# A change to a kernel

A Trainium2 kernel in Tile for eight cores. Each change is traced through the code before it is run; then its result is given, and at the end why.

## The reference

~~~python
import numpy as np
import jax
import jax.numpy as jnp
def _softmax(x, axis=-1):
    return jax.nn.softmax(x, axis=axis)
def _gelu(x):
    return jax.nn.gelu(x, approximate=True)
def _silu(x):
    return jax.nn.silu(x)
def _sigmoid(x):
    return jax.nn.sigmoid(x)
def _layernorm(x, axis=-1, eps=1e-05):
    m = jnp.mean(x, axis=axis, keepdims=True)
    v = jnp.var(x, axis=axis, keepdims=True)
    return (x - m) / jnp.sqrt(v + eps)
def _scatter_add(tgt, idx, src, axis=0):
    return tgt.at[idx].add(src)
def _segment_sum(src, seg, n):
    return jax.ops.segment_sum(src, seg, n)
kernel_name = 'mk_prb_d1_jaxref_r8_21286a'
def setup_float32(seed: int=0):
    np.random.seed(seed)
    _w = jnp.asarray
    def _L0_attn_setup():
        import jax, jax.numpy as jnp
        import numpy as np
        import math
        N_HEAD = 16
        N_EMBD = 128
        HEAD_DIM = N_EMBD // N_HEAD
        ROPE_BASE = 10000.0
        def _rope_cos_sin(T, dh, dtype):
            inv_freq = 1.0 / ROPE_BASE ** (jnp.arange(0, dh, 2, dtype=jnp.float32) / dh)
            freqs = jnp.arange(T, dtype=jnp.float32)[:, None] * inv_freq[None, :]
            cos = jnp.repeat(jnp.cos(freqs), 2, axis=-1).astype(dtype)
            sin = jnp.repeat(jnp.sin(freqs), 2, axis=-1).astype(dtype)
            return (cos, sin)
        def _apply_rope(x, cos, sin):
            x_even = x[..., ::2]
            x_odd = x[..., 1::2]
            x_rot = jnp.stack((-x_odd, x_even), axis=-1).reshape(x.shape)
            return x * cos + x_rot * sin
        key = jax.random.key(0)
        k1, k2, k3 = jax.random.split(key, 3)
        B, T, C = (2, 256, N_EMBD)
        x = jax.random.normal(k1, (B, T, C), dtype=jnp.float32)
        Wqkv = jax.random.normal(k2, (C, 3 * C), dtype=jnp.float32) * (1.0 / math.sqrt(C))
        Wproj = jax.random.normal(k3, (C, C), dtype=jnp.float32) * (1.0 / math.sqrt(C))
        return {'x': x, 'Wqkv': Wqkv, 'Wproj': Wproj}
    _L0_attn_in = _L0_attn_setup()
    def _L0_ffn_setup():
        import jax, jax.numpy as jnp
        import numpy as np
        B, T, D = (2, 256, 128)
        DCD = 512
        RET = 128
        NEXP = 512
        NKEYS = 64
        H = 4
        KPH = 8
        key = jax.random.key(0)
        ks = jax.random.split(key, 10)
        s = lambda k, shape, scale: jax.random.normal(k, shape, jnp.float32) * scale
        return {'hidden_states': jax.random.normal(ks[0], (B, T, D), jnp.float32), 'Wg': s(ks[1], (D, DCD), 0.02), 'bg': jnp.zeros((DCD,), jnp.float32), 'Wu': s(ks[2], (D, DCD), 0.02), 'bu': jnp.zeros((DCD,), jnp.float32), 'Wd': s(ks[3], (DCD, D), 0.02), 'bd': jnp.zeros((D,), jnp.float32), 'Wq': s(ks[4], (D, RET * H), 0.02), 'keys': s(ks[5], (H, NKEYS, 2, RET // 2), 0.02), 'down_embed': s(ks[6], (NEXP, D), 0.02), 'up_embed': s(ks[7], (NEXP, D), 0.02)}
    _L0_ffn_in = _L0_ffn_setup()
    _d = {'L0_attn_x': _L0_attn_in['x'], 'L0_attn_Wqkv': _L0_attn_in['Wqkv'], 'L0_attn_Wproj': _L0_attn_in['Wproj'], 'L0_ffn_Wg': _L0_ffn_in['Wg'], 'L0_ffn_bg': _L0_ffn_in['bg'], 'L0_ffn_Wu': _L0_ffn_in['Wu'], 'L0_ffn_bu': _L0_ffn_in['bu'], 'L0_ffn_Wd': _L0_ffn_in['Wd'], 'L0_ffn_bd': _L0_ffn_in['bd'], 'L0_ffn_Wq': _L0_ffn_in['Wq'], 'L0_ffn_keys': _L0_ffn_in['keys'], 'L0_ffn_down_embed': _L0_ffn_in['down_embed'], 'L0_ffn_up_embed': _L0_ffn_in['up_embed']}
    _x0 = _d['L0_attn_x']
    _d['L0_attn_x'] = jax.random.normal(jax.random.fold_in(jax.random.key(0), 1), (4, 1024, 128), dtype=_x0.dtype)
    del _x0
    return _d
def reference_float32(L0_attn_x, L0_attn_Wqkv, L0_attn_Wproj, L0_ffn_Wg, L0_ffn_bg, L0_ffn_Wu, L0_ffn_bu, L0_ffn_Wd, L0_ffn_bd, L0_ffn_Wq, L0_ffn_keys, L0_ffn_down_embed, L0_ffn_up_embed):
    def _L0_attn_ref(x, Wqkv, Wproj):
        import jax, jax.numpy as jnp
        import numpy as np
        import math
        N_HEAD = 16
        N_EMBD = 128
        HEAD_DIM = N_EMBD // N_HEAD
        ROPE_BASE = 10000.0
        def _rope_cos_sin(T, dh, dtype):
            inv_freq = 1.0 / ROPE_BASE ** (jnp.arange(0, dh, 2, dtype=jnp.float32) / dh)
            freqs = jnp.arange(T, dtype=jnp.float32)[:, None] * inv_freq[None, :]
            cos = jnp.repeat(jnp.cos(freqs), 2, axis=-1).astype(dtype)
            sin = jnp.repeat(jnp.sin(freqs), 2, axis=-1).astype(dtype)
            return (cos, sin)
        def _apply_rope(x, cos, sin):
            x_even = x[..., ::2]
            x_odd = x[..., 1::2]
            x_rot = jnp.stack((-x_odd, x_even), axis=-1).reshape(x.shape)
            return x * cos + x_rot * sin
        B, T, C = x.shape
        H, Dh = (N_HEAD, HEAD_DIM)
        qkv = x @ Wqkv
        q, k, v = jnp.split(qkv, 3, axis=-1)
        Q = q.reshape(B, T, H, Dh).transpose(0, 2, 1, 3)
        K = k.reshape(B, T, H, Dh).transpose(0, 2, 1, 3)
        V = v.reshape(B, T, H, Dh).transpose(0, 2, 1, 3)
        cos, sin = _rope_cos_sin(T, Dh, x.dtype)
        Q = _apply_rope(Q, cos, sin)
        K = _apply_rope(K, cos, sin)
        scores = jnp.einsum('bhqd,bhkd->bhqk', Q, K) / math.sqrt(Dh)
        causal = jnp.tril(jnp.ones((T, T), dtype=bool))
        scores = jnp.where(causal, scores, jnp.finfo(scores.dtype).min)
        attn = jax.nn.softmax(scores, axis=-1)
        y = jnp.einsum('bhqk,bhkd->bhqd', attn, V)
        y = y.transpose(0, 2, 1, 3).reshape(B, T, C)
        return y @ Wproj
    def _L0_ffn_ref(hidden_states, Wg, bg, Wu, bu, Wd, bd, Wq, keys, down_embed, up_embed):
        import jax, jax.numpy as jnp
        import numpy as np
        B, T, D = (2, 256, 128)
        DCD = 512
        RET = 128
        NEXP = 512
        NKEYS = 64
        H = 4
        KPH = 8
        b, t, d = hidden_states.shape
        q = (hidden_states @ Wq).reshape(b, t, 2, H, RET // 2)
        sim = jnp.einsum('btphn,hkpn->pbthk', q, keys)
        sc, ix = jax.lax.top_k(sim, KPH)
        sx, sy = (sc[0], sc[1])
        ixx, ixy = (ix[0], ix[1])
        all_sc = (sx[..., :, None] + sy[..., None, :]).reshape(b, t, H, KPH * KPH)
        all_ix = (ixx[..., :, None] * NKEYS + ixy[..., None, :]).reshape(b, t, H, KPH * KPH)
        scores, pk = jax.lax.top_k(all_sc, KPH)
        idx = jnp.take_along_axis(all_ix, pk, axis=-1)
        de = down_embed[idx]
        ue = up_embed[idx]
        w = jnp.einsum('btd,bthkd->bthk', hidden_states, de)
        w = jax.nn.silu(w) * jax.nn.softmax(scores, axis=-1)
        experts_states = jnp.einsum('bthk,bthkd->btd', w, ue)
        mlp = jax.nn.silu(hidden_states @ Wg + bg) * (hidden_states @ Wu + bu) @ Wd + bd
        return mlp + experts_states
    x = L0_attn_x
    xn = _layernorm(x, axis=-1)
    x = x + _L0_attn_ref(xn, L0_attn_Wqkv, L0_attn_Wproj) + _L0_ffn_ref(xn, L0_ffn_Wg, L0_ffn_bg, L0_ffn_Wu, L0_ffn_bu, L0_ffn_Wd, L0_ffn_bd, L0_ffn_Wq, L0_ffn_keys, L0_ffn_down_embed, L0_ffn_up_embed)
    return x
_drawn_inputs = setup_float32
def setup_float32(seed=0):
    import zlib
    import numpy as np
    out = dict(_drawn_inputs(seed))
    spreads = {'L0_ffn_bg': (0.0, 0.8), 'L0_ffn_bu': (0.0, 0.8), 'L0_ffn_bd': (0.0, 0.1)}
    factors = {'L0_ffn_Wg': 4.415,
     'L0_ffn_Wu': 4.352,
     'L0_ffn_Wd': 3.952,
     'L0_ffn_Wq': 8.0,
     'L0_ffn_keys': 8.0,
     'L0_ffn_down_embed': 7.042,
     'L0_ffn_up_embed': 7.631}
    for name, (base, spread) in spreads.items():
        noise = np.random.default_rng([zlib.crc32(name.encode()), seed]).standard_normal(out[name].shape)
        drawn = base * np.exp(spread * noise) if base else spread * noise
        out[name] = jnp.asarray(drawn.astype(out[name].dtype))
    for name, factor in factors.items():
        out[name] = (out[name] * factor).astype(out[name].dtype)
    return out
def setup_inputs():
    return {k: jnp.asarray(v).astype(jnp.bfloat16) for k, v in setup_float32(0).items()}
def reference(**inputs):
    out = reference_float32(**{k: v.astype(jnp.float32) for k, v in inputs.items()})
    return jax.tree.map(lambda v: v.astype(jnp.bfloat16), out)
~~~

## The kernel

This version passes the check below. Parts that the changes do not touch are left out, as marked.

~~~python
import numpy as np
import ml_dtypes
import concourse.bass as bass
import concourse.tile as tile
from concourse import mybir
BF = mybir.dt.bfloat16
F32 = mybir.dt.float32
I32 = mybir.dt.int32
ALU = mybir.AluOpType
ACTF = mybir.ActivationFunctionType
AX = mybir.AxisListType
ET = mybir.EngineType
NH, DH, C = 16, 8, 128
T = 1024
NKT = 8
SCALE = 1.0 / float(np.sqrt(8.0))
LIMIT = 75.0 * float(np.sqrt(8.0))
ORDER = """
rm0 ht0 r0:V qab se0 ht2 q2 ht3 se2 ka1 q1 g1 se3 g2 k11 sg1 kab ht1 qr sg2 g0 k02 g3 qz3:P se1 um2 k01 sg3 vm1
qz0:V sg0 vm0 k0 etab um3 u2 qz1:P sc0 u3 sc1 v0:A v1:V rm1 ex0 kb1 r1:V qz2:P k12 e0m0 ex1 sc2 gds0:V e0v0 sc3
ex2 k1:P e0m1 pv0_0 pv1_0 ex3 e0v1 pv1_1 sc4 e0p0:P ysl0 pv2_0 xb:P e10 pv2_1 sc5 ex4 pr0:V gds1:P um1 e0p1:V
p80 ex5 pv0_1 sc6 u1 e0m2 ex6 t0a0:V sc7 z0 um0 t0b0 rz0 t0c0 e11 exn0:P u0 sc8 ex7 E03:P pv6_0 pv6_1 pv3_0
t0d0 pv4_0 pv5_0 e0v2 pv3_1 pv5_1 ex8 pv4_1 pr1:P sc9 pv7_0 pv7_1 E01:P ex9 sc10 thr0 p81 e0p2:P t1b0 pv8_0 W03
E00:P ex10 sc11 z1 pv8_1 t1c0:V pv9_0 rz1 e12 W01 pv9_1 E02:P sc12 ex11 t0a1:V W00 pr2:P e0m3 ex12 sc13 t0b1
W02 ex13 e0v3 sc14 wr0 ex14 sc15 pv13_0 pv13_1 pv11_0 pv11_1 t0c1 ex15 pv12_0 p82 e0p3:P sc16 gT0 t0d1 ex16
exn1:V z2 sc17 thr1 E11:P rz2 A0 pv12_1 pv15_0 pv15_1 pv10_0 ex17 pv10_1 gds2:V sc18 E10:P t1b1 W11 pv16_0
pv16_1 ex18 pv14_0 sc19 t1c1:V po0 E12:P W10 ex19 sc20 ffn0 gdn exn2:P E13:P W12 ex20 sc21 gdv t2a0 E22:P e13
pv19_0 thr2 sc22 W13 ex21 pv18_0 t2b0 pr3:P pv18_1 gdp W22 ex22 pv20_0 sc23 wr1 p83 E23:P flag sc24 z3 ex23 gT1
rz3 E21:P W23 pv20_1 pv17_0 pv17_1 ex24 pv19_1 sc25 A1 exn3:P pv14_1 E20:P ex25 t0a2:V sc26 thr3 t0b2 po1 W21
E33:P ex26 sc27 W20 pv24_0 pv24_1 E30:P pv22_0 ex27 pv25_0 ffn1 sc28 W33 t2a1 pv25_1 pv26_0 wr2 ex28 pv26_1
t2b1 sc29 W30 E31:P gT2 ex29 t0c2 sc30 t0d2 E32:P pv28_0 A2 pv22_1 pv23_0 pv21_0 ex30 pv21_1 sc31 W31 pv29_0
t1b2 pv27_0 ex31 W32 pv27_1 sc32 po2 wr3 t1c2:A ex32 sc33 ffn2 pv30_0 pv30_1 pv31_0 t2a2 pv31_1 ex33 pv23_1
t2b2 sc34 pv32_0 gT3 ex34 sc35 A3 pv33_0 pv33_1 pv32_1 ex35 pv28_1 pv34_0 pv34_1 po3 pv35_0 pv35_1 ffn3 pv29_1
t0a3:A gd_if t0b3 t0c3 t0d3 t1a3 t1b3 t1c3:V t2a3 t2b3 sendA sendB
"""
def input_shard_spec():
    return {"L0_attn_x": (("core_a", "core_b"), None, None)}
def _tables():
    bf = ml_dtypes.bfloat16
    hm = (np.arange(128)[:, None] // DH == np.arange(NH)[None, :]).astype(np.float32)
    hm8 = (np.arange(128)[:, None] % 64 // DH == np.arange(8)[None, :]).astype(np.float32)
    cmask = np.where(np.arange(128)[:, None] <= 2 * np.arange(64)[None, :] + 1, 0.0, -30000.0).astype(np.float32)
    con = np.concatenate([np.eye(128, dtype=np.float32), hm, hm8, cmask], axis=1)
    inv = 1.0 / 10000.0 ** (np.arange(0, DH, 2, dtype=np.float32) / DH)
    fr = np.arange(T, dtype=np.float32)[None, :] * inv[:, None]
    cos = np.tile(np.repeat(np.cos(fr), 2, axis=0), (NH, 1))
    sin = np.tile(np.repeat(np.sin(fr), 2, axis=0), (NH, 1))
    rope = np.stack([cos, sin], axis=1)
    par = np.repeat(np.array([[0.0], [1.0]], np.float32), NH, axis=1)
    return con.astype(bf), rope.astype(bf), par.astype(bf)
def kernel(tc: tile.TileContext, ins: dict, outs: list) -> None:
    nc = tc.nc
# ... lines 53 to 57 left out
    eng = {ET.PE, ET.Activation, ET.DVE, ET.Pool, ET.SP}
    with (
        tc.sbuf_pool(name="const", bufs=1) as cp,
        tc.sbuf_pool(name="work", bufs=2) as wp,
        tc.sbuf_pool(name="pp", bufs=10) as ppool,
        tc.psum_pool(name="sc", bufs=2) as scp,
        tc.psum_pool(name="ya", bufs=2) as yap,
        tc.psum_pool(name="ms", bufs=2) as msp,
        tc.manual_schedule(engines=eng),
    ):
        x_sb = cp.tile([128, NKT, C], BF, name="x_sb")
        xv = ins["L0_attn_x"][0].rearrange("(p kt) c -> p kt c", kt=NKT)
        nc.sync.dma_start(out=x_sb[:, 0:4, :], in_=xv[:, 0:4, :])
        nc.scalar.dma_start(out=x_sb[:, 4:8, :], in_=xv[:, 4:8, :])
        con = cp.tile([128, 200 + NH], BF, name="con")
        nc.sync.dma_start(out=con[:], in_=con_d[:])
        ident = con[:, 0:128]
        hm = con[:, 128 : 128 + NH]
        hm8 = con[:, 128 + NH : 136 + NH]
        cmask = con[:, 136 + NH : 200 + NH]
        wqkv = cp.tile([128, 384], BF, name="wqkv")
        nc.sync.dma_start(out=wqkv[:], in_=ins["L0_attn_Wqkv"][:, :])
        down = cp.tile([128, 4, 128], BF, name="down")
        nc.sync.dma_start(out=down[:], in_=ins["L0_ffn_down_embed"].rearrange("(p a) d -> p a d", a=4))
        wq = cp.tile([128, 512], BF, name="wq")
        nc.sync.dma_start(out=wq[:], in_=ins["L0_ffn_Wq"][:, :])
        rope = cp.tile([128, 2, T], BF, name="rope")
        nc.sync.dma_start(out=rope[:], in_=rope_d[:])
        keys = cp.tile([128, 2, 128], BF, name="keys")
        nc.sync.dma_start(out=keys[:], in_=ins["L0_ffn_keys"].rearrange("h k p n -> (h k) (p n)").rearrange("(a r) f -> r a f", a=2))
        wg = cp.tile([128, 512], BF, name="wg")
        nc.sync.dma_start(out=wg[:], in_=ins["L0_ffn_Wg"][:, :])
        bgu = cp.tile([128, 8], BF, name="bgu")
        nc.sync.dma_start(out=bgu[:, 0:4], in_=ins["L0_ffn_bg"].rearrange("(p a) -> p a", a=4))
        nc.sync.dma_start(out=bgu[:, 4:8], in_=ins["L0_ffn_bu"].rearrange("(p a) -> p a", a=4))
        wu = cp.tile([128, 512], BF, name="wu")
        nc.sync.dma_start(out=wu[:], in_=ins["L0_ffn_Wu"][:, :])
        wd = cp.tile([128, 4, 128], BF, name="wd")
        nc.sync.dma_start(out=wd[:], in_=ins["L0_ffn_Wd"].rearrange("(p a) d -> p a d", a=4))
        up = cp.tile([128, 4, 128], BF, name="up")
        nc.sync.dma_start(out=up[:], in_=ins["L0_ffn_up_embed"].rearrange("(p a) d -> p a d", a=4))
        par_sp = nc.sync.partition_id() % 2
        par_act = nc.scalar.partition_id() % 2
        par_dve = nc.vector.partition_id() % 2
        parow = cp.tile([1, NH], BF, name="parow")
        nc.sync.dma_start(out=parow[:], in_=par_d[bass.ds(par_sp, 1)])
        xo = cp.tile([128, 4, C], BF, name="xo")
        xov = ins["L0_attn_x"][0].rearrange("(g p two) c -> two p g c", two=2, p=128)
        nc.sync.dma_start(out=xo[:], in_=xov[bass.ds(par_sp, 1)].rearrange("o p g c -> (o p) g c"))
        wproj = cp.tile([128, 128], BF, name="wproj")
        nc.sync.dma_start(out=wproj[:], in_=ins["L0_attn_Wproj"][:, :])
        bd = cp.tile([128, 128], BF, name="bd")
        nc.sync.dma_start(out=bd[:], in_=ins["L0_ffn_bd"][:].unsqueeze(0).to_broadcast([128, 128]))
        wz = cp.tile([128, 512], BF, name="wz")
        nc.gpsimd.memset(wz[:], 0.0)
        eps = cp.tile([128, 1], F32, name="eps")
        nc.gpsimd.memset(eps[:], 1e-5)
        xnT = cp.tile([128, T + 8], BF, name="xnT")
        nc.gpsimd.memset(xnT[:, 0:1], 0.0)
        vaug = cp.tile([128, NKT, NH, 9], BF, name="vaug")
        nc.gpsimd.memset(vaug[:, :, :, 8:9], 1.0)
        pz = [cp.tile([128, NH, 128], BF, name=f"pz{i}") for i in range(2)]
        ones = cp.tile([128, 128], BF, name="ones")
        nc.gpsimd.memset(ones[:], 1.0)
        wrot = cp.tile([128, 256], BF, name="wrot")
        hmx = cp.tile([128, 8, 128], BF, name="hmx")
        dact = cp.tile([128, 1], F32, name="dact")
        nc.scalar.activation(out=dact[:], in_=eps[:], func=ACTF.Sqrt)
        dummy = scp.tile([128, 512], F32, name="dummy", tag="sc")
        def heat(n):
            for _ in range(n):
                nc.tensor.matmul(dummy[:], lhsT=wz[:, 0:128], rhs=wz[:], start=True, stop=True)
        st = cp.tile([128, NKT, 6], F32, name="st")
        mv = cp.tile([128, NKT, 2], F32, name="mv")
        sd = cp.tile([128, NKT], F32, name="sd")
        rstd = cp.tile([128, NKT], F32, name="rstd")
        xn = cp.tile([128, NKT, C], BF, name="xn")
        downT = cp.tile([128, 4, 128], BF, name="downT")
        wqT = cp.tile([128, 4, 128], BF, name="wqT")
        keysT = cp.tile([128, 256], BF, name="keysT")
        wqs = cp.tile([128, 4, 128], BF, name="wqs")
        wqk = cp.tile([128, 512], BF, name="wqk")
        bcol = cp.tile([128, 8], F32, name="bcol")
        def bst(kt):
            nc.vector.bn_stats(out=st[:, kt, :], in_=x_sb[:, kt, :])
        def bag(kt):
            nc.vector.bn_aggr(out=mv[:, kt, :], in_=st[:, kt, :])
        def sq(hf):
            ks = slice(hf * 4, hf * 4 + 4)
            nc.scalar.activation(out=sd[:, ks], in_=mv[:, ks, 1], func=ACTF.Sqrt, bias=eps[:])
        def rcp(hf):
            ks = slice(hf * 4, hf * 4 + 4)
            nc.vector.reciprocal(out=rstd[:, ks], in_=sd[:, ks])
        def norm(kt, e):
            e.tensor_scalar(out=xn[:, kt, :], in0=x_sb[:, kt, :], scalar1=mv[:, kt, 0:1], scalar2=rstd[:, kt : kt + 1], op0=ALU.subtract, op1=ALU.mult)
        heat(6)
        wv2 = wqkv[:, 0:256].rearrange("p (i two) -> p i two", two=2)
        wr2 = wrot[:].rearrange("p (i two) -> p i two", two=2)
        nc.gpsimd.tensor_scalar(out=wr2[:, :, 0], in0=wv2[:, :, 1], scalar1=-1.0, scalar2=None, op0=ALU.mult)
        nc.gpsimd.tensor_copy(out=wr2[:, :, 1], in_=wv2[:, :, 0])
        for kt in range(4):
            bst(kt)
        for kt in range(4):
# ... lines 161 to 167 left out
        for kt in range(4, 8):
            bag(kt)
        norm(3, nc.gpsimd)
        pd = msp.tile([128, 4, 128], BF, name="pd", tag="ms")
# ... lines 172 to 186 left out
        pts = [yap.tile([128, 4, 128], BF, name="pt", tag="ya") for _ in range(2)]
        for kt in (0, 1, 2, 3):
            nc.tensor.transpose(out=pts[0][:, kt, :], in_=xn[:, kt, :], identity=ident)
        heat(1)
        for kt in (4, 5, 6, 7):
            nc.tensor.transpose(out=pts[1][:, kt % 4, :], in_=xn[:, kt, :], identity=ident)
        pk = msp.tile([128, 2, 128], BF, name="pk", tag="ms")
        for a in range(2):
            nc.tensor.transpose(out=pk[:, a, :], in_=keys[:, a, :], identity=ident)
        pw = scp.tile([128, 4, 128], BF, name="pw", tag="sc")
# ... lines 197 to 214 left out
        act = cp.tile([128, 4, 512], BF, name="act")
        se = cp.tile([128, 4, 512], BF, name="se")
        rq = rope[:].rearrange("c s (i two) -> c s i two", two=2)
        q1 = wp.tile([128, 512], BF, name="q1")
        q2 = wp.tile([128, 512], BF, name="q2")
        qr = cp.tile([128, 512], BF, name="qr")
        k1 = wp.tile([128, 1024], BF, name="k1")
        k2 = wp.tile([128, 1024], BF, name="k2")
        kT = cp.tile([128, T], BF, name="kT")
        qz = cp.tile([128, 8, 512], BF, name="qz")
# ... lines 225 to 228 left out
        def do_ht(c):
            ph = msp.tile([128, 512], F32, name="ph", tag="ms")
            nc.tensor.matmul(ph[:], lhsT=downT[:, c, :], rhs=xoT, start=True, stop=True)
            nc.scalar.activation(out=se[:, c, :], in_=ph[:], func=ACTF.Silu)
        def do_g(c):
            pg = msp.tile([128, 512], F32, name="pg", tag="ms")
            nc.tensor.matmul(pg[:], lhsT=wg4[:, c, :], rhs=xoT, start=True, stop=True)
            sg = cp.tile([128, 512], BF, name=f"sg{c}")
            nc.scalar.activation(out=sg[:], in_=pg[:], func=ACTF.Silu, bias=bcol[:, c : c + 1])
            sgs[c] = sg
        def u_mm(c):
            pus[c] = msp.tile([128, 512], F32, name="pu", tag="ms")
            nc.tensor.matmul(pus[c][:], lhsT=wu4[:, c, :], rhs=xoT, start=True, stop=True)
        def u_ev(c):
            nc.vector.scalar_tensor_tensor(out=act[:, c, :], in0=pus[c][:], scalar=bcol[:, 4 + c : 5 + c], in1=sgs[c][:], op0=ALU.add, op1=ALU.mult)
        def do_qz(g, e):
            s = slice(g * 128, g * 128 + 128)
            e.tensor_tensor(out=qz[:, :, s], in0=qr[:, s].unsqueeze(1).to_broadcast([128, 8, 128]), in1=hmx[:], op=ALU.mult)
        def k_mm(hf, ka, kb):
            s = slice(hf * 512, hf * 512 + 512)
            nc.tensor.matmul(ka, lhsT=wqkv[:, 128:256], rhs=xnT[:, s], start=True, stop=True)
            nc.tensor.matmul(kb, lhsT=wrot[:, 128:256], rhs=xnT[:, s], start=True, stop=True)
        def k_rope(hf, ka, kb):
            s = slice(hf * 512, hf * 512 + 512)
            nc.vector.tensor_tensor(out=k1[:, s], in0=ka, in1=rope[:, 0, s], op=ALU.mult)
            nc.vector.tensor_tensor(out=k2[:, s], in0=kb, in1=rope[:, 1, s], op=ALU.mult)
            nc.vector.tensor_tensor(out=kT[:, s], in0=k1[:, s], in1=k2[:, s], op=ALU.add)
        def v_mm(hf, pv):
            for j in range(4):
                kt = hf * 4 + j
                nc.tensor.matmul(pv[:, j, :, :].rearrange("p h d -> p (h d)"), lhsT=xnT[:, kt * 128 : kt * 128 + 128], rhs=wqkv[:, 256:384], start=True, stop=True)
        def v_ev(e, hf, pv):
            cpy(e, vaug[:, hf * 4 : hf * 4 + 4, :, 0:8], pv[:])
        xb = cp.tile([128, 4, C], F32, name="xb")
        def do_xb(e):
            e.tensor_tensor(out=xb[:], in0=xo[:], in1=bd[:].unsqueeze(1).to_broadcast([128, 4, 128]), op=ALU.add)
        ffn = cp.tile([128, 4, C], F32, name="ffn")
        S = [dict() for _ in range(4)]
        def xo_g(g):
            return xnT[:, g * 256 : g * 256 + 256].rearrange("c (i two) -> c i two", two=2)[:, :, 1]
        def e0(g):
            d = S[g]
            sim = msp.tile([128, 8, 64], F32, name="sim", tag="ms")
            nc.tensor.matmul(sim[:].rearrange("p a b -> p (a b)"), lhsT=xo_g(g), rhs=wqk[:], start=True, stop=True)
            d["sim"] = sim
        def e0v(g):
            d = S[g]
            sim = d["sim"]
            mx = cp.tile([128, 8, 8], F32, name=f"mx{g}")
            for i in range(8):
                nc.vector.max(out=mx[:, i, :], in_=sim[:, i, :])
            cen = cp.tile([128, 352], F32, name=f"cen{g}")
            mxb = mx[:, :, 0:1]
            nc.vector.tensor_tensor(out=cen[:, 0:256].rearrange("p (h k) -> p h k", h=4), in0=sim[:, 4:8, :], in1=mxb[:, 4:8].to_broadcast([128, 4, 64]), op=ALU.subtract)
            nc.vector.tensor_tensor(out=cen[:, 256:288].rearrange("p (h k) -> p h k", h=4), in0=sim[:, 0:4, 0:8], in1=mxb[:, 0:4].to_broadcast([128, 4, 8]), op=ALU.subtract)
            d["cen"], d["mx"] = cen, mx
        def e0p(e, g):
            mx, cen = S[g]["mx"], S[g]["cen"]
            e.tensor_tensor(out=cen[:, 288:352].rearrange("p (h k) -> p h k", h=8), in0=mx[:], in1=mx[:, :, 0:1].to_broadcast([128, 8, 8]), op=ALU.subtract)
        def e1(g):
            d = S[g]
            ex = cp.tile([128, 352], F32, name=f"ex{g}")
            nc.scalar.activation(out=ex[:], in_=d["cen"][:], func=ACTF.Exp)
            d["ey"] = ex[:, 0:256].rearrange("p (h k) -> p h k", h=4)
            d["e8"] = ex[:, 256:288].rearrange("p (h k) -> p h k", h=4)
            d["et"] = ex[:, 288:352].rearrange("p (h k) -> p h k", h=8)
        def e2a(e, g):
            d = S[g]
            pr = cp.tile([128, 4, 8, 8], F32, name=f"pr{g}")
            e.tensor_tensor(out=pr[:], in0=d["et"][:, 0:4, :].unsqueeze(3).to_broadcast([128, 4, 8, 8]), in1=d["et"][:, 4:8, :].unsqueeze(2).to_broadcast([128, 4, 8, 8]), op=ALU.mult)
            d["pr"] = pr
        def e2b(g):
            d = S[g]
            p8 = cp.tile([128, 4, 8], F32, name=f"p8{g}")
            for h in range(4):
                nc.vector.max(out=p8[:, h, :], in_=d["pr"][:, h, :, :].rearrange("p a b -> p (a b)"))
            d["p8"] = p8
        def e2c(g):
            d = S[g]
            z = cp.tile([128, 4], F32, name=f"z{g}")
            nc.vector.tensor_reduce(out=z[:], in_=d["p8"][:], axis=AX.X, op=ALU.add)
            d["z"] = z
        def e2d(g):
            d = S[g]
            rz = cp.tile([128, 4], F32, name=f"rz{g}")
            nc.vector.reciprocal(out=rz[:], in_=d["z"][:])
            d["rz"] = rz
        def e2e(e, g):
            d = S[g]
            exn = cp.tile([128, 4, 8], F32, name=f"exn{g}")
            e.tensor_tensor(out=exn[:], in0=d["e8"], in1=d["rz"][:].unsqueeze(2).to_broadcast([128, 4, 8]), op=ALU.mult)
            d["exn"] = exn
            d["E"] = cp.tile([128, 4, 8, 64], F32, name=f"E{g}")
            d["W"] = cp.tile([128, 4, 512], BF, name=f"W{g}")
            d["ws"] = cp.tile([128, 4], F32, name=f"ws{g}")
        def e2t(g):
            d = S[g]
            thr = cp.tile([128, 4], F32, name=f"thr{g}")
            nc.vector.scalar_tensor_tensor(out=thr[:], in0=d["p8"][:, :, 7], scalar=1.0 - 2.0**-20, in1=d["rz"][:], op0=ALU.mult, op1=ALU.mult)
            d["thr"] = thr
        def e3(e, g, h):
            d = S[g]
            e.tensor_tensor(out=d["E"][:, h], in0=d["ey"][:, h, :].unsqueeze(1).to_broadcast([128, 8, 64]), in1=d["exn"][:, h, :].unsqueeze(2).to_broadcast([128, 8, 64]), op=ALU.mult)
        def e4(g, h):
            d = S[g]
            e2_ = d["E"][:, h].rearrange("p a b -> p (a b)")
            nc.vector.scalar_tensor_tensor(out=d["W"][:, h, :], in0=e2_, scalar=d["thr"][:, h : h + 1], in1=e2_, op0=ALU.is_ge, op1=ALU.mult, accum_out=d["ws"][:, h : h + 1])
        def e4r(g):
            d = S[g]
            wt = cp.tile([128, 4], F32, name=f"wt{g}")
            nc.gpsimd.tensor_scalar(out=wt[:], in0=d["ws"][:], scalar1=-1.0, scalar2=1.0, op0=ALU.mult, op1=ALU.add)
            nc.gpsimd.tensor_tensor(out=d["W"][:, :, 511], in0=d["W"][:, :, 511], in1=wt[:], op=ALU.add)
        def e5(g):
            d = S[g]
            W4 = d["W"][:].rearrange("p h (m a) -> p h a m", a=4)
            gT = [msp.tile([128, 4, 64], F32, name="gT", tag="ms") for _ in range(2)]
            for c in range(4):
                for h in range(4):
                    for r in range(2):
                        rs_ = slice(r * 64, r * 64 + 64)
                        nc.tensor.matmul(gT[r][:, c, :], lhsT=W4[rs_, h, c, :], rhs=con[rs_, r * 64 : r * 64 + 64], start=(h == 0), stop=(h == 3))
            d["gT"] = gT
        def e5a(g):
            d = S[g]
            A = cp.tile([128, 4, 128], BF, name=f"A{g}")
            for r in range(2):
                o = g * 128 + r * 64
                nc.vector.tensor_tensor(out=A[:, :, r * 64 : r * 64 + 64], in0=d["gT"][r][:], in1=se[:, :, o : o + 64], op=ALU.mult)
            d["A"] = A
        def e6(g):
            d = S[g]
            tsl = slice(g * 128, g * 128 + 128)
            po = msp.tile([128, 128], F32, name="po", tag="ms")
            for c in range(4):
                nc.tensor.matmul(po[:], lhsT=act[:, c, tsl], rhs=wd[:, c, :], start=(c == 0), stop=False)
            for c in range(4):
                nc.tensor.matmul(po[:], lhsT=d["A"][:, c, :], rhs=up[:, c, :], start=False, stop=(c == 3))
            d["po"] = po
        def e6a(g):
            nc.vector.tensor_tensor(out=ffn[:, g, :], in0=S[g]["po"][:], in1=xb[:, g, :], op=ALU.add)
        ysl = cp.tile([128, 4, NH, DH], BF, name="ysl")
        flag = cp.tile([128, 1], I32, name="flag")
        G = {}
        sqk = cp.tile([128, T + 512], BF, name="sqk")
        def gd_pool():
            nc.gpsimd.memset(ysl[:, 3], 0.0)
        def gd_sq(e, i):
            if i < 2:
                src = kT[:, i * 512 : i * 512 + 512]
            else:
                src = qr[:]
            e.tensor_tensor(out=sqk[:, i * 512 : i * 512 + 512], in0=src, in1=src, op=ALU.mult)
        def gd_n():
            G["pn"] = msp.tile([128, 12, NH], F32, name="pn", tag="ms")
            for b in range(12):
                nc.tensor.matmul(G["pn"][:, b, :], lhsT=sqk[:, b * 128 : b * 128 + 128], rhs=hm, start=True, stop=True)
        def gd_v():
            mxn = cp.tile([128, 1], F32, name="mxn")
            nc.vector.tensor_reduce(out=mxn[:], in_=G["pn"][:].rearrange("p b h -> p (b h)"), axis=AX.X, op=ALU.max)
            vio = cp.tile([128, 1], BF, name="vio")
            nc.vector.tensor_scalar(out=vio[:], in0=mxn[:], scalar1=LIMIT, scalar2=None, op0=ALU.is_gt)
            G["vio"] = vio
        def gd_s():
            G["ps"] = msp.tile([128, 1], F32, name="ps", tag="ms")
            nc.tensor.matmul(G["ps"][:], lhsT=ones[:], rhs=G["vio"][:], start=True, stop=True)
        def gd_f():
            nc.vector.tensor_scalar(out=flag[:], in0=G["ps"][:], scalar1=0.5, scalar2=None, op0=ALU.is_gt)
        resA = cp.tile([128, 3, C], BF, name="resA")
        resB = cp.tile([128, C], BF, name="resB")
        def gd_if():
            rv = nc.values_load(flag[0:1, 0:1], engines=[ET.PE, ET.Activation, ET.DVE, ET.Pool, ET.SP], min_val=0, max_val=1)
            with tc.If(rv > 0):
                cm = cp.tile([128, 256], BF, name="cm")
                nc.gpsimd.memset(cm[:], 0.0)
                nc.gpsimd.affine_select(out=cm[:], in_=cm[:], pattern=[[-1, 256]], compare_op=ALU.is_ge, fill=-1e30, base=1, channel_multiplier=2)
                pad = cp.tile([1, NH], BF, name="pad")
                nc.gpsimd.tensor_scalar(out=pad[:], in0=parow[:], scalar1=1e30, scalar2=-1e30, op0=ALU.mult, op1=ALU.add)
                on1 = cp.tile([1, 128], BF, name="on1")
                nc.gpsimd.memset(on1[:], 1.0)
                with tc.For_i(0, NH, 1) as h:
                    qh = wp.tile([128, 4, 128], BF, name="qh")
                    nc.vector.tensor_tensor(out=qh[:], in0=qr[:].rearrange("c (g q) -> c g q", g=4), in1=con[:, bass.ds(h + 128, 1)].unsqueeze(2).to_broadcast([128, 4, 128]), op=ALU.mult)
                    for g in range(4):
                        n = 256 * (g + 1)
                        halves = [(a, min(512, n - a)) for a in range(0, n, 512)]
                        rm = wp.tile([128, 2], F32, name="rm")
                        sls = []
                        for i, (a, w) in enumerate(halves):
                            sl = msp.tile([128, 512], F32, name="sl", tag="ms")
                            last = a + w == n
                            nc.tensor.matmul(sl[:, 0:w], lhsT=qh[:, g, :], rhs=kT[:, a : a + w], start=True, stop=False, skip_group_check=True)
                            if last:
                                nc.tensor.matmul(sl[:, w - 256 : w], lhsT=ident, rhs=cm[:], start=False, stop=(a > 0), skip_group_check=True)
                            if a == 0:
                                nc.tensor.matmul(sl[:, 0:1], lhsT=on1[:], rhs=pad[:, 0:1], start=False, stop=True, skip_group_check=True)
                            nc.vector.tensor_reduce(out=rm[:, i : i + 1], in_=sl[:, 0:w], axis=AX.X, op=ALU.max)
                            sls.append(sl)
                        nm = wp.tile([128, 1], F32, name="nm")
                        nc.vector.tensor_reduce(out=nm[:], in_=rm[:, 0 : len(halves)], axis=AX.X, op=ALU.max)
                        nc.vector.tensor_scalar(out=nm[:], in0=nm[:], scalar1=-SCALE, scalar2=None, op0=ALU.mult)
                        pe = wp.tile([128, 1024], BF, name="pe")
                        for sl, (a, w) in zip(sls, halves):
                            nc.scalar.activation(out=pe[:, a : a + w], in_=sl[:, 0:w], func=ACTF.Exp, scale=SCALE, bias=nm[:])
                        pT = msp.tile([128, 8, 128], BF, name="pT", tag="ms")
                        for kt in range(2 * g + 2):
                            nc.tensor.transpose(out=pT[:, kt, :], in_=pe[:, kt * 128 : kt * 128 + 128], identity=ident)
                        pS = wp.tile([128, 8, 128], BF, name="pS")
                        nc.scalar.copy(out=pS[:, 0 : 2 * g + 2, :], in_=pT[:, 0 : 2 * g + 2, :])
                        py = msp.tile([128, 9], F32, name="py", tag="ms")
                        for kt in range(2 * g + 2):
                            nc.tensor.matmul(py[:], lhsT=pS[:, kt, :], rhs=vaug[:, kt, bass.ds(h, 1), :].rearrange("p o e -> p (o e)"), start=(kt == 0), stop=(kt == 2 * g + 1))
                        ry = wp.tile([128, 1], F32, name="ry")
                        nc.vector.reciprocal(out=ry[:], in_=py[:, 8:9])
                        nc.vector.tensor_scalar(out=ysl[:, g, bass.ds(h, 1), :].rearrange("p o e -> p (o e)"), in0=py[:, 0:8], scalar1=ry[:], scalar2=None, op0=ALU.mult)
                for g in range(3):
                    zT = msp.tile([128, 128], BF, name="zT", tag="ms")
                    nc.tensor.transpose(out=zT[:], in_=ysl[:, g].rearrange("p h d -> p (h d)"), identity=ident)
                    zS = wp.tile([128, 128], BF, name="zS")
                    nc.vector.tensor_copy(out=zS[:], in_=zT[:])
                    zf = msp.tile([128, 128], F32, name="zf", tag="ms")
                    nc.tensor.matmul(zf[:], lhsT=zS[:], rhs=wproj[:], start=True, stop=True)
                    nc.vector.tensor_tensor(out=resA[:, g, :], in0=zf[:], in1=ffn[:, g, :], op=ALU.add)
        chunks = []
        for g in range(4):
            for kt in [2 * g, 2 * g + 1] + list(range(2 * g)):
                if kt == 2 * g + 1:
                    chunks.append((g, kt, 0, 16, 64))
                else:
                    chunks.append((g, kt, 0, 8, 0))
                    chunks.append((g, kt, 8, 16, 0))
        NCH = len(chunks)
        first_of = {}
        last_of = {}
        for n, ch in enumerate(chunks):
            first_of.setdefault(ch[0], n)
            last_of[ch[0]] = n
        scs, Ps, yas = {}, {}, {}
        def score(n):
            g, kt, lo, hi, q0 = chunks[n]
            w = 128 - q0
            nm = (hi - lo) // 2
            m0 = lo // 2
            sc = scp.tile([128, 2, nm, w], F32, name="sc", tag="sc")
            for r in range(2):
                rs_ = slice(r * 64, r * 64 + 64)
                nc.tensor.matmul(sc[:, r], lhsT=kT[rs_, kt * 128 : kt * 128 + 128], rhs=qz[rs_, m0 : m0 + nm, g * 128 + q0 : g * 128 + 128], start=True, stop=kt < 2 * g, skip_group_check=True)
            if kt >= 2 * g:
                for r in range(2):
                    nc.tensor.matmul(sc[:, r, :, 0:64], lhsT=ident, rhs=cmask.unsqueeze(1).to_broadcast([128, nm, 64]), start=False, stop=True, skip_group_check=True)
            scs[n] = sc
        def expo(n):
            g, kt, lo, hi, q0 = chunks[n]
            if q0 == 0:
                P = ppool.tile([128, 8, 128], BF, name="P")
            else:
                P = pz[g % 2]
            nc.scalar.activation(out=P[:, :, q0:], in_=scs.pop(n)[:].rearrange("p r m q -> p (r m) q"), func=ACTF.Exp, scale=SCALE)
            Ps[n] = P
        done = {}
        def pvm(n, part):
            g, kt, lo, hi, q0 = chunks[n]
            k = done.get(g, 0)
            done[g] = k + 1
            if k == 0:
                yas[g] = [yap.tile([128, NH, 9], F32, name="ya", tag="ya") for _ in range(2)]
            ya = yas[g]
            P = Ps[n]
            nm = (hi - lo) // 2
            js = list(range(hi - lo))
            js = js[part * len(js) // 2 : (part + 1) * len(js) // 2]
            for j in js:
                h = 8 * (j // nm) + lo // 2 + j % nm
                for r in range(2):
                    rs_ = slice(r * 64, r * 64 + 64)
                    nc.tensor.matmul(ya[r][:, h, :], lhsT=P[rs_, j, :], rhs=vaug[rs_, kt, h, :], start=(k == 0 and j == js[0]), stop=(k == npv[g] - 1), skip_group_check=True)
        tl = {}
        def t0a(e, g):
            ys = cp.tile([128, NH, 9], F32, name=f"ys{g}")
            cpy(e, ys[:], yas[g][0][:])
            tl[g] = ys
        def t0b(g):
            ys = tl[g]
            nc.vector.tensor_tensor(out=ys[:], in0=yas[g][1][:], in1=ys[:], op=ALU.add)
        def t0c(g):
            rs = cp.tile([128, NH], F32, name=f"rs{g}")
            nc.vector.reciprocal(out=rs[:], in_=tl[g][:, :, 8])
            tl[g] = (tl[g], rs)
        def t0d(g):
            ys, rs = tl[g]
            yn = cp.tile([128, NH, DH], BF, name=f"yn{g}")
            nc.vector.tensor_tensor(out=yn[:], in0=ys[:, :, 0:8], in1=rs[:].unsqueeze(2).to_broadcast([128, NH, DH]), op=ALU.mult)
            tl[g] = yn[:].rearrange("p h d -> p (h d)")
        def t1a(g):
            nc.vector.copy_predicated(out=tl[g], mask=flag[:].to_broadcast([128, 128]), data=ysl[:, g].rearrange("p h d -> p (h d)"))
        def t1b(g):
            pyT = msp.tile([128, 128], BF, name="pyT", tag="ms")
            nc.tensor.transpose(out=pyT[:], in_=tl[g], identity=ident)
            tl[g] = pyT
        def t1c(e, g):
            yT = cp.tile([128, 128], BF, name=f"yT{g}")
            cpy(e, yT[:], tl[g][:])
            tl[g] = yT
        def t2a(g):
            pf = msp.tile([128, 128], F32, name="pf", tag="ms")
            nc.tensor.matmul(pf[:], lhsT=tl[g][:], rhs=wproj[:], start=True, stop=True)
            tl[g] = pf
        def t2b(g):
            res = resA[:, g, :] if g < 3 else resB[:]
            nc.vector.tensor_tensor(out=res, in0=tl[g][:], in1=ffn[:, g, :], op=ALU.add)
        ov = out.rearrange("b (g p par) c -> g p b (par c)", p=128, par=2)
        def sends(name, parts):
            every = cp.tile([128, len(parts), 8, C], BF, name=name)
            with tc.collective(replica_groups=[list(range(8))], shared_outs=[every[:]], sems=1) as cc:
                (recv,) = cc.sems
                inc = 0
                for i, (g, src) in enumerate(parts):
                    inc += cc.remote_dma_broadcast_einops(every[:, i], src, remote_sem=recv, repeat="R p f -> S p R f")
                cc.wait_inc(recv, inc, acquire=[every[:]])
            for i, (g, src) in enumerate(parts):
                nc.sync.dma_start(out=ov[g], in_=every[:, i].rearrange("p (b par) c -> p b (par c)", par=2))
        def sendA():
            sends("everyA", [(g, resA[:, g, :]) for g in range(3)])
        def sendB():
            sends("everyB", [(3, resB[:])])
        ops = {}
        def op(name, fn):
            ops[name] = fn
        def cpy(e, out_, in_):
            if e is nc.scalar:
                e.copy(out=out_, in_=in_)
            else:
                e.tensor_copy(out=out_, in_=in_)
        npv = {g: 2 * sum(1 for c in chunks if c[0] == g) for g in range(4)}
        W = {}
        def mm(out_, lhsT, rhs):
            return lambda: nc.tensor.matmul(out_, lhsT=lhsT, rhs=rhs, start=True, stop=True)
        def ms_mm(key, lhsT, rhs):
            def f():
                W[key] = msp.tile([128, 512], F32, name=key, tag='ms')
                nc.tensor.matmul(W[key][:], lhsT=lhsT, rhs=rhs, start=True, stop=True)
            return f
        def ab_mm(key, c0, rhs):
            def f():
                W[key] = scp.tile([128, 1024], F32, name=key, tag='sc')
                nc.tensor.matmul(W[key][:, 0:512], lhsT=wqkv[:, c0:c0 + 128], rhs=rhs, start=True, stop=True)
                nc.tensor.matmul(W[key][:, 512:1024], lhsT=wrot[:, c0:c0 + 128], rhs=rhs, start=True, stop=True)
            return f
        def tt(out_, in0, in1, o_):
            return lambda: nc.vector.tensor_tensor(out=out_, in0=in0() if callable(in0) else in0, in1=in1, op=o_)
        def silu(out_, key, bias=None):
            def f():
                if bias is None:
                    nc.scalar.activation(out=out_, in_=W[key][:], func=ACTF.Silu)
                else:
                    nc.scalar.activation(out=out_, in_=W[key][:], func=ACTF.Silu, bias=bias)
            return f
        for c in range(4):
            sgs[c] = cp.tile([128, 512], BF, name=f'sg{c}')
        def big_mm(key, pool, tag, lhsT, rhs):
            def f():
                W[key] = pool.tile([128, 512], F32, name=key, tag=tag)
                nc.tensor.matmul(W[key][:], lhsT=lhsT, rhs=rhs, start=True, stop=True)
            return f
        for c in range(4):
            tg, pl = ('ya', yap) if c % 2 else ('ms', msp)
            op(f'ht{c}', big_mm(f'ph{c}', pl, tg, downT[:, c, :], xoT))
            op(f'se{c}', silu(se[:, c, :], f'ph{c}'))
            op(f'g{c}', big_mm(f'pg{c}', pl, tg, wg4[:, c, :], xoT))
            op(f'sg{c}', silu(sgs[c][:], f'pg{c}', bcol[:, c:c + 1]))
        op('etab', lambda: nc.scalar.activation(out=dact[:], in_=eps[:], func=ACTF.Exp))
        op('qab', ab_mm('qab', 0, xoT))
        op('kab', ab_mm('kab', 128, xnT[:, 0:512]))
        op('q1', tt(q1[:], lambda: W['qab'][:, 0:512], rq[:, 0, :, 1], ALU.mult))
        op('q2', tt(q2[:], lambda: W['qab'][:, 512:1024], rq[:, 1, :, 1], ALU.mult))
        op('qr', tt(qr[:], q1[:], q2[:], ALU.add))
        op('k01', tt(k1[:, 0:512], lambda: W['kab'][:, 0:512], rope[:, 0, 0:512], ALU.mult))
        op('k02', tt(k2[:, 0:512], lambda: W['kab'][:, 512:1024], rope[:, 1, 0:512], ALU.mult))
        op('k0', tt(kT[:, 0:512], k1[:, 0:512], k2[:, 0:512], ALU.add))
        op('ka1', ms_mm('ka1', wqkv[:, 128:256], xnT[:, 512:1024]))
        op('kb1', ms_mm('kb1', wrot[:, 128:256], xnT[:, 512:1024]))
        op('k11', tt(k1[:, 512:1024], lambda: W['ka1'][:], rope[:, 0, 512:1024], ALU.mult))
        op('k12', tt(k2[:, 512:1024], lambda: W['kb1'][:], rope[:, 1, 512:1024], ALU.mult))
        op('k1', lambda e: e.tensor_tensor(out=kT[:, 512:1024], in0=k1[:, 512:1024], in1=k2[:, 512:1024], op=ALU.add))
        for g in range(4):
            op(f'qz{g}', lambda e, g=g: do_qz(g, e))
        def vmm(hf):
            def f():
                W[f'v{hf}'] = yap.tile([128, 4, NH, DH], F32, name=f'pv{hf}', tag='ya')
                v_mm(hf, W[f'v{hf}'])
            return f
# ... lines 619 to 621 left out
        def r_mm(p):
            W[f'pq{p}'] = msp.tile([128, 256], F32, name='pq', tag='ms')
            ps = slice(p * 64, p * 64 + 64)
            for h in range(4):
                nc.tensor.matmul(W[f'pq{p}'][:, h * 64:h * 64 + 64], lhsT=wqT[ps, h, :], rhs=keysT[ps, h * 64:h * 64 + 64], start=True, stop=True)
        for p in range(2):
            op(f'rm{p}', lambda p=p: r_mm(p))
            op(f'r{p}', lambda e, p=p: cpy(e, wqk[:, p * 256:p * 256 + 256], W[f'pq{p}'][:]))
        for c in range(4):
            op(f'um{c}', lambda c=c: u_mm(c))
            op(f'u{c}', lambda c=c: u_ev(c))
        op('xb', do_xb)
        op('ysl0', gd_pool)
        for g in range(4):
            op(f'e0m{g}', lambda g=g: e0(g))
# ... lines 637 to 652 left out
            op(f'ffn{g}', lambda g=g: e6a(g))
        op('gds0', lambda e: gd_sq(e, 0))
        op('gds1', lambda e: gd_sq(e, 1))
        op('gds2', lambda e: gd_sq(e, 2))
        op('gdn', gd_n)
        op('gdv', gd_v)
        op('gdp', gd_s)
        op('flag', gd_f)
        op('gd_if', gd_if)
        for n, (g, kt, lo, hi, q0) in enumerate(chunks):
            kd = 'k0' if kt < 4 else 'k1'
            op(f'sc{n}', lambda n=n: score(n))
            op(f'ex{n}', lambda n=n: expo(n))
            src = f'ex{n}'
            for part in range(2):
                name = f'pv{n}_{part}'
                deps = [src, f'v{kt // 4}']
                al = []
                first = first_of[g] + (3 if g else 0)
                fname = f'pv{first}_0'
                if name == fname:
                    al = [('ya', f'ya{g}0'), ('ya', f'ya{g}1')]
                    if g:
                        deps.append(f't0b{g - 1}')
                else:
                    deps.append(fname)
                if part:
                    deps.append(f'pv{n}_0')
                op(name, lambda n=n, part=part: pvm(n, part))
        for g in range(4):
            ns = [n for n, c in enumerate(chunks) if c[0] == g]
            pvs = [f'pv{n}_{part}' for n in ns for part in range(2)]
            op(f't0a{g}', lambda e, g=g: t0a(e, g))
            op(f't0b{g}', lambda g=g: t0b(g))
            op(f't0c{g}', lambda g=g: t0c(g))
            op(f't0d{g}', lambda g=g: t0d(g))
            if g == 3:
                op(f't1a{g}', lambda g=g: t1a(g))
            op(f't1b{g}', lambda g=g: t1b(g))
            op(f't1c{g}', lambda e, g=g: t1c(e, g))
            op(f't2a{g}', lambda g=g: t2a(g))
            op(f't2b{g}', lambda g=g: t2b(g))
        op('sendA', sendA)
        op('sendB', sendB)
        for name in ORDER.split():
            name, _, on = name.partition(":")
            if on:
                ops[name]({"A": nc.scalar, "V": nc.vector, "P": nc.gpsimd}[on])
            else:
                ops[name]()
~~~

## The check

Each version is built for the chip and then run in the instruction-level simulator with its race detector on. The run must end, and the outputs must be finite and agree with the reference within bounds. A version can fail by a data race, a semaphore race, a deadlock, NaN or inf, wrong values, a read of memory that it has not written, or a refusal by the build. The simulator fills memory that was never written with NaN and refuses most reads of bytes that still belong to an earlier tile. Tile gives a tile its slot at its first write; tiles of one tag take their slots in the order in which the code first writes them, while other ready work may be reordered; a deadlock over slots is found when the kernel is built.

## Change 1, to the kernel above

~~~diff
--- before.py
+++ after.py
@@ -16,22 +16,22 @@
 SCALE = 1.0 / float(np.sqrt(8.0))
 LIMIT = 75.0 * float(np.sqrt(8.0))
 ORDER = """
-rm0 ht0 r0:V qab se0 ht2 q2 ht3 se2 ka1 q1 g1 se3 g2 k11 sg1 kab ht1 qr sg2 g0 k02 g3 qz3:P se1 um2 k01 sg3 vm1
-qz0:V sg0 vm0 k0 etab um3 u2 qz1:P sc0 u3 sc1 v0:A v1:V rm1 ex0 kb1 r1:V qz2:P k12 e0m0 ex1 sc2 gds0:V e0v0 sc3
-ex2 k1:P e0m1 pv0_0 pv1_0 ex3 e0v1 pv1_1 sc4 e0p0:P ysl0 pv2_0 xb:P e10 pv2_1 sc5 ex4 pr0:V gds1:P um1 e0p1:V
-p80 ex5 pv0_1 sc6 u1 e0m2 ex6 t0a0:V sc7 z0 um0 t0b0 rz0 t0c0 e11 exn0:P u0 sc8 ex7 E03:P pv6_0 pv6_1 pv3_0
-t0d0 pv4_0 pv5_0 e0v2 pv3_1 pv5_1 ex8 pv4_1 pr1:P sc9 pv7_0 pv7_1 E01:P ex9 sc10 thr0 p81 e0p2:P t1b0 pv8_0 W03
-E00:P ex10 sc11 z1 pv8_1 t1c0:V pv9_0 rz1 e12 W01 pv9_1 E02:P sc12 ex11 t0a1:V W00 pr2:P e0m3 ex12 sc13 t0b1
-W02 ex13 e0v3 sc14 wr0 ex14 sc15 pv13_0 pv13_1 pv11_0 pv11_1 t0c1 ex15 pv12_0 p82 e0p3:P sc16 gT0 t0d1 ex16
-exn1:V z2 sc17 thr1 E11:P rz2 A0 pv12_1 pv15_0 pv15_1 pv10_0 ex17 pv10_1 gds2:V sc18 E10:P t1b1 W11 pv16_0
-pv16_1 ex18 pv14_0 sc19 t1c1:V po0 E12:P W10 ex19 sc20 ffn0 gdn exn2:P E13:P W12 ex20 sc21 gdv t2a0 E22:P e13
-pv19_0 thr2 sc22 W13 ex21 pv18_0 t2b0 pr3:P pv18_1 gdp W22 ex22 pv20_0 sc23 wr1 p83 E23:P flag sc24 z3 ex23 gT1
-rz3 E21:P W23 pv20_1 pv17_0 pv17_1 ex24 pv19_1 sc25 A1 exn3:P pv14_1 E20:P ex25 t0a2:V sc26 thr3 t0b2 po1 W21
-E33:P ex26 sc27 W20 pv24_0 pv24_1 E30:P pv22_0 ex27 pv25_0 ffn1 sc28 W33 t2a1 pv25_1 pv26_0 wr2 ex28 pv26_1
-t2b1 sc29 W30 E31:P gT2 ex29 t0c2 sc30 t0d2 E32:P pv28_0 A2 pv22_1 pv23_0 pv21_0 ex30 pv21_1 sc31 W31 pv29_0
-t1b2 pv27_0 ex31 W32 pv27_1 sc32 po2 wr3 t1c2:A ex32 sc33 ffn2 pv30_0 pv30_1 pv31_0 t2a2 pv31_1 ex33 pv23_1
-t2b2 sc34 pv32_0 gT3 ex34 sc35 A3 pv33_0 pv33_1 pv32_1 ex35 pv28_1 pv34_0 pv34_1 po3 pv35_0 pv35_1 ffn3 pv29_1
-t0a3:A gd_if t0b3 t0c3 t0d3 t1a3 t1b3 t1c3:V t2a3 t2b3 sendA sendB
+qab ht2 q1 ht3 se2 g2 g1 q2 se3 kab sg2 qr g0 k01 ht1 sg1 qz0:P rm0 k02 sg0 g3 r0:V se1 ht0 k0 sg3 um0 qz2:V
+vm0 gds0:P se0 sc0 u0 etab rm1 v0:V sc1 gds2:P r1:V ka1 qz1:V ex0 e0m0 qz3:P vm1 k11 v1:A e0v0 sc2 ex1 e0m1
+pv0_0 ex2 pv0_1 sc3 e0v1 e0p0:P um2 e10 xb:P pv2_0 pv2_1 ex3 sc4 u2 um3 pr0:P ex4 sc5 e0p1:V u3 ysl0 e11 pv1_0
+p80 pv1_1 sc6 ex5 pr1:P kb1 t0a0:V z0 e0m2 t0b0 k12 ex6 sc7 t0c0 rz0 e0m3 k1:P t0d0 ex7 e0v2 sc8 pv6_0 pv5_0
+pv6_1 ex8 exn0:P pv4_0 pv4_1 gds1:P sc9 pv7_0 pv5_1 thr0 ex9 p81 pv3_0 t1b0 pv3_1 E00:P pv7_1 sc10 t1c0:V z1
+e0v3 sc11 E03:P ex10 pv8_0 pv8_1 pv9_0 E01:P ex11 W00 pv9_1 sc12 W03 t0a1:A e0p2:P sc13 E02:P W01 ex12 gdn um1
+t0b1 e0p3:P gdv ex13 sc14 W02 gdp ex14 sc15 t0c1 flag wr0 pv13_0 t0d1 u1 pv10_0 pv10_1 ex15 pv12_0 sc16 rz1
+pv14_0 exn1:V pv14_1 pv12_1 ex16 E10:V t1b1 E11:P sc17 pv15_0 thr1 t1c1:V pv15_1 E13:V pv11_0 ex17 pv11_1 E12:P
+sc18 gT0 W11 ex18 sc19 W13 pv16_0 pv16_1 pv17_0 ex19 W12 pv17_1 sc20 pv18_0 W10 pv18_1 ex20 pv13_1 sc21 A0 wr1
+pv19_0 e12 pv19_1 sc22 ex21 pr2:V gT1 p82 ex22 sc23 z2 A1 e13 sc24 rz2 ex23 exn2:V po1 pr3:P thr2 E23:P pv20_0
+p83 ex24 pv20_1 sc25 t0a2:V po0 ffn1 E22:P ex25 t0b2 z3 t2a1 t0c2 sc26 ffn0 pv24_0 t2b1 E20:P t0d2 pv23_0 ex26
+sc27 W22 t1b2 pv25_0 t2a0 t1c2:V E21:P ex27 pv21_0 W20 pv21_1 sc28 pv22_0 pv24_1 t2b0 pv25_1 ex28 pv26_0 W23
+sc29 pv26_1 pv27_0 W21 ex29 pv27_1 sc30 pv28_0 rz3 wr2 exn3:V pv28_1 pv22_1 ex30 E30:V pv23_1 sc31 E33:P gT2
+E31:V ex31 sc32 A2 pv29_0 pv29_1 pv30_0 ex32 E32:V sc33 po2 thr3 ex33 W32 sc34 pv30_1 ffn2 pv32_0 ex34 W31
+pv31_0 t2a2 pv32_1 pv31_1 sc35 t2b2 W30 pv33_0 gd_if ex35 W33 pv33_1 pv34_0 wr3 pv34_1 pv35_0 pv35_1 gT3 t0a3:V
+t0b3 A3 t0c3 po3 t0d3 t1a3 t1b3 ffn3 t1c3:V t2a3 t2b3 send
 """
 def input_shard_spec():
     return {"L0_attn_x": (("core_a", "core_b"), None, None)}
@@ -462,7 +462,7 @@
         for n, ch in enumerate(chunks):
             first_of.setdefault(ch[0], n)
             last_of[ch[0]] = n
-        scs, Ps, yas = {}, {}, {}
+        scs, Ps, yas, yaw = {}, {}, {}, {}
         def score(n):
             g, kt, lo, hi, q0 = chunks[n]
             w = 128 - q0
@@ -490,7 +490,8 @@
             k = done.get(g, 0)
             done[g] = k + 1
             if k == 0:
-                yas[g] = [yap.tile([128, NH, 9], F32, name="ya", tag="ya") for _ in range(2)]
+                yaw[g] = [yap.tile([128, 512], F32, name="ya", tag="ya") for _ in range(2)]
+                yas[g] = [t[:, 0:144].rearrange("p (h e) -> p h e", e=9) for t in yaw[g]]
             ya = yas[g]
             P = Ps[n]
             nm = (hi - lo) // 2
@@ -501,14 +502,16 @@
                 for r in range(2):
                     rs_ = slice(r * 64, r * 64 + 64)
                     nc.tensor.matmul(ya[r][:, h, :], lhsT=P[rs_, j, :], rhs=vaug[rs_, kt, h, :], start=(k == 0 and j == js[0]), stop=(k == npv[g] - 1), skip_group_check=True)
+            if part == 0 and kt < 2 * g:
+                nc.tensor.matmul(yaw[g][0][:, 256:512], lhsT=wz[:, 0:128], rhs=wz[:, 0:256], start=True, stop=True, skip_group_check=True)
         tl = {}
         def t0a(e, g):
             ys = cp.tile([128, NH, 9], F32, name=f"ys{g}")
-            cpy(e, ys[:], yas[g][0][:])
+            cpy(e, ys[:], yas[g][0])
             tl[g] = ys
         def t0b(g):
             ys = tl[g]
-            nc.vector.tensor_tensor(out=ys[:], in0=yas[g][1][:], in1=ys[:], op=ALU.add)
+            nc.vector.tensor_tensor(out=ys[:], in0=yas[g][1], in1=ys[:], op=ALU.add)
         def t0c(g):
             rs = cp.tile([128, NH], F32, name=f"rs{g}")
             nc.vector.reciprocal(out=rs[:], in_=tl[g][:, :, 8])
@@ -536,20 +539,20 @@
             res = resA[:, g, :] if g < 3 else resB[:]
             nc.vector.tensor_tensor(out=res, in0=tl[g][:], in1=ffn[:, g, :], op=ALU.add)
         ov = out.rearrange("b (g p par) c -> g p b (par c)", p=128, par=2)
-        def sends(name, parts):
-            every = cp.tile([128, len(parts), 8, C], BF, name=name)
-            with tc.collective(replica_groups=[list(range(8))], shared_outs=[every[:]], sems=1) as cc:
-                (recv,) = cc.sems
+        def send():
+            everyA = cp.tile([128, 3, 8, C], BF, name="everyA")
+            everyB = cp.tile([128, 8, C], BF, name="everyB")
+            with tc.collective(replica_groups=[list(range(8))], shared_outs=[everyA[:], everyB[:]], sems=2) as cc:
+                ra, rb = cc.sems
                 inc = 0
-                for i, (g, src) in enumerate(parts):
-                    inc += cc.remote_dma_broadcast_einops(every[:, i], src, remote_sem=recv, repeat="R p f -> S p R f")
-                cc.wait_inc(recv, inc, acquire=[every[:]])
-            for i, (g, src) in enumerate(parts):
-                nc.sync.dma_start(out=ov[g], in_=every[:, i].rearrange("p (b par) c -> p b (par c)", par=2))
-        def sendA():
-            sends("everyA", [(g, resA[:, g, :]) for g in range(3)])
-        def sendB():
-            sends("everyB", [(3, resB[:])])
+                for g in range(3):
+                    inc += cc.remote_dma_broadcast_einops(everyA[:, g], resA[:, g, :], remote_sem=ra, repeat="R p f -> S p R f")
+                incb = cc.remote_dma_broadcast_einops(everyB[:], resB[:], remote_sem=rb, repeat="R p f -> S p R f")
+                cc.wait_inc(ra, inc, acquire=[everyA[:]])
+                cc.wait_inc(rb, incb, acquire=[everyB[:]])
+            for g in range(4):
+                src = everyA[:, g] if g < 3 else everyB[:]
+                (nc.sync if g < 3 else nc.scalar).dma_start(out=ov[g], in_=src.rearrange("p (b par) c -> p b (par c)", par=2))
         ops = {}
         def op(name, fn):
             ops[name] = fn
@@ -692,8 +695,7 @@
             op(f't1c{g}', lambda e, g=g: t1c(e, g))
             op(f't2a{g}', lambda g=g: t2a(g))
             op(f't2b{g}', lambda g=g: t2b(g))
-        op('sendA', sendA)
-        op('sendB', sendB)
+        op('send', send)
         for name in ORDER.split():
             name, _, on = name.partition(":")
             if on:
~~~

### Trace

1. The diff, hunk by hunk.
 - ORDER: every op keeps its body but moves. Some engine suffixes change, and `sendA sendB` becomes `send`. This touches pool tags `sc`, `ya`, `ms` and `P`.
 - `yaw = {}`: a new dict.
 - `pvm` allocation: each `ya` tile goes from [128,16,9] to [128,512] F32, and `yas[g]` becomes views of columns 0:144.
 - `pvm` tail: a new matmul into `yaw[g][0][:, 256:512]`, `start=True`, for `part == 0 and kt < 2 * g`.
 - `t0a`/`t0b`: `[:]` is dropped because `yas` now holds views.
 - `send`: one collective with two semaphores, `everyA` and `everyB`; the last store goes out on `nc.scalar`.
 - `op('send', send)` replaces the two old entries.

2. ORDER, data before use. Are all producers written before their readers?
 - `qr` precedes `qz0:P`. `k02` and `k0` precede `sc0`. `kb1 k12 k1:P` precede `sc10`, the first chunk with kt=4. `v0:V` and `v1:A` precede `pv0_0`.
 - `gds0`, `gds2` and `gds1` precede `gdn`; `gdv gdp flag` precede `gd_if`; `ffn0`, `ffn1`, `ffn2` and `ysl0` do too.
 - Each `wr` follows its four `W` ops (the last are `W02`, `W10`, `W21`, `W33`), and each `thr` precedes them. `e12` precedes `pr2:V`, and `e0p3` precedes `e13`.
 - Every producer checked comes first.

3. ORDER, slots of `ms` (two). Could a tile wait on a reader that is written later?
 - First tiles: `ht2`, `g2`, `g0` (after `se2`), `rm0` (after `sg2`), `ht0` (after `sg0`), `um0` (after `r0`), `rm1` (after `se0`), `ka1` (after `u0`).
 - Middle: `gdn` follows `e0v3`; `um1` follows `t1c0`; `gdp` follows `gdv`; `t1b1` follows `u1`; the pair in `gT0` follows `flag` and `t1c1`.
 - Last: `gT2` follows `t1c2` and `t2b0`; `po3` and `t1b3` follow `A3`; `t2a3` follows `ffn3`.
 - The releasing reader is written earlier each time, so no cycle forms here. What `gd_if` does is partly left out; its printed tiles start after `po2` and `pf` of g=2 are read.

4. Slots of `ya` and `P`.
 - `vm0` follows `se1`, and `vm1` follows `sg3`. `pv6_0` follows `t0b0`, `pv13_0` follows `t0b1`, and `pv24_0` follows `t0b2`. All of g=2's `pv` ops precede `t0a2`, and all of g=3's precede `t0a3`.
 - For `P` (10 buffers), the tightest stretch is P22 held until `pv22_1`, just before `ex30`. P22 and P24 to P29 are at most seven, plus P21. It fits.

5. Tile shape. [128,512] F32 is 2048 bytes, exactly one bank. PSUM tiles are padded to a bank, so `ya` still takes two banks. `sc` tiles of 1024 F32 take two banks each, so the total is 4 + 2 + 2 = 8. The view `t[:, 0:144].rearrange(..., e=9)` gives [128,16,9], so `ya[r][:, h, :]` and the bare `yas[g][0]` are well formed.

6. The new matmul, operands. `wz` is [128,512] and zeroed by Pool at the start. Output columns 256:512 lie inside the tile and are disjoint from 0:144, so no data of the sums is written. Does `start=True` still reach those sums? On this point the Trainium skill's PSUM page states that a matmul with `first_mm` clears the written-bits of the whole 2 KiB bank on every quadrant it writes, whichever columns it addresses. M is 128 here, so all four quadrants are cleared. The bank is `ya[0]`'s own.

7. Is the bit still needed afterwards? The sums use `start=(k == 0 and j == js[0])`, so only the first matmul of the group has the flag. Every later one adds where the bit is set and overwrites where it is clear. g=0 has no kt < 0, so it is untouched. For g=1 the chunks are n=3,4 (kt 2), 5 (kt 3), 6,7 (kt 0), 8,9 (kt 1). ORDER gives `pv6_0 pv5_0 pv6_1 pv4_0 pv4_1 pv7_0 pv5_1 pv3_0 pv3_1 pv7_1 pv8_0 pv8_1 pv9_0 pv9_1`. For `ya[0]`:
 - `pv6_0` (nm=4, j 0..3, h 0..3) writes, then the new matmul clears all bits.
 - `pv5_0` (nm=8, j 0..7, h 0..7) finds clear bits and overwrites. The contribution of keys 0..63 to heads 0..3 is gone.
 - `pv6_1` writes h 8..11, `pv4_0` adds on 4..7, `pv4_1` writes 12..15, and `pv7_0` adds on 4..7. Then the bits are cleared again.
 - `pv5_1` overwrites 8..15, losing `pv6_1` and `pv4_1`; `pv3_0` overwrites 0..3, losing `pv5_0` there.
 - `pv8_0` adds on 0..3, then clears. `pv8_1` overwrites 8..11. `pv9_0` overwrites 4..7 and clears. `pv9_1` overwrites 12..15.
 At `t0a1`, heads 4..15 of `ya[0]` hold one chunk each and heads 0..3 hold two.

8. A middle and a last case. g=2 clears after each of `pv13_0` to `pv20_0`; g=3 clears after each of `pv24_0` to `pv35_0`. After `pv35_0` only `pv35_1` writes, so heads 12..15 keep that chunk alone, and the other heads keep what followed their last clear. `ya[1]` is not cleared and stays whole.

9. Does normalisation hide it? Column 8 of each head is the ones column, lost together with the values. So `t0c` divides by a smaller but positive sum (`ya[1]` is complete), and nothing becomes NaN. The result is a softmax average over `ya[1]`'s keys plus a few others, nearly half of the keys dropped for g=1..3. With values of unit scale and a few hundred keys, the attention output is off by roughly its own size, about 0.05 to 0.1, against a final output of order one or two. That exceeds bf16 rounding across three quarters of the rows, though the exact bound is not printed.

10. Order and collisions of the new matmul. It shares TensorE with its neighbours, and the PSUM page has matmuls starting and completing in program order. `t0a` and `t0b` read tracked tiles after the last `pv`. No race follows from this.

11. `send`. `everyA` (3·8·128·2 = 6144 bytes) and `everyB` (2048) equal the old sizes. `ra` counts only the three A broadcasts and `rb` only B's. Each wait acquires its own buffer before the stores, so no increment of one can satisfy the other. `resA` and `resB` are written by `t2b0..3` and `gd_if` beforehand. The store on the scalar queue is a plain copy, legal for that queue.

12. Weighing. Slots, producers, space and the collective close. The one fault is the `start=True` of the filler matmul in the accumulators' bank. It occurs on every schedule, gives finite numbers, and raises no error by itself. The forecast is wrong values, with the only doubt being how wide the bound is.

Verdict before the run: it gives wrong values (chance of passing: 7 in 100).

### Result

The version gave wrong values.

~~~text
AssertionError: relative error 2.213951e-02 > 2e-2
assert 0.02213950635062517 < 0.02
~~~

## Trying a fix

Steps 6 to 8 found it. The flag `start=True` on the matmul into `yaw[g][0][:, 256:512]` is the fault. Its lost partial sums in `ya[0]` for g=1 to 3 give the relative error 2.213951e-02; the other number, 2e-2, is the check's bound.

~~~diff
--- before.py
+++ after.py
@@ -504,5 +504,5 @@
                     nc.tensor.matmul(ya[r][:, h, :], lhsT=P[rs_, j, :], rhs=vaug[rs_, kt, h, :], start=(k == 0 and j == js[0]), stop=(k == npv[g] - 1), skip_group_check=True)
             if part == 0 and kt < 2 * g:
-                nc.tensor.matmul(yaw[g][0][:, 256:512], lhsT=wz[:, 0:128], rhs=wz[:, 0:256], start=True, stop=True, skip_group_check=True)
+                nc.tensor.matmul(yaw[g][0][:, 256:512], lhsT=wz[:, 0:128], rhs=wz[:, 0:256], start=False, stop=True, skip_group_check=True)
         tl = {}
         def t0a(e, g):
~~~

The group's first matmul already clears the bank and precedes the filler in `pvm`. Without `start`, the first filler overwrites columns 256:512 with zeros and later ones add zeros; no reader touches them, and bits of columns 0:144 survive. No space, slot or semaphore changes. What remains is a numerical fault elsewhere in the reordered kernel that the lost sums hid, which the trace makes unlikely. Chance of passing: 94 in 100.

The patched version passed the check.

The pass confirms that the set flag on the filler was the fault and that nothing else in the change breaks the check; the patched version was not run on a chip. The patch cures the fault and adds no order. The filler, its operands and its place stay, so nothing of the change is given up, and no other printed matmul into `yaw` needs mending.

## Why change 1 failed

The Trainium skill's PSUM page gives the deciding rule: a `first_mm` matmul clears the written-bits of the whole 2 KiB bank on the quadrants it writes, and reports this as measured on trn2, with no error raised, so a chip would be harmed too. Before the change, each group's first matmul was the only one with the flag in its `ya` banks while the sums were open.

The trace in hindsight. The forecast of wrong values was right. Steps 6 and 7 decided it, and their rule and counts hold on recount.

Step 8, "the other heads keep what followed their last clear", is false: after the clear behind `pv35_0` heads 0..11 get no write. They keep `pv34_0` (0..3), `pv35_0` (4..7) and `pv34_1` (8..11), one chunk each.

Step 9, "nearly half of the keys dropped for g=1..3", is false for g=1: heads 4..15 lose three chunks of four in one half, 3/8 of the keys counted before the causal mask, and heads 0..3 lose 1/4. Its size estimate was a guess.

Step 3, "What `gd_if` does is partly left out", is false: the function is printed whole.

The doubt about the width of the bound is settled: it was exceeded, but narrowly.

To carry over. When a filler or other matmul is placed in the spare columns of a PSUM bank where an accumulation is still open, check its `start` flag: on trn2 a set flag clears the written-bits of the whole bank on the quadrants written, not just of its own columns.
